# Relation-gate computation in edge preparation: row sums and bias moved from the vector engine to the scalar engine, relation table built earlier on GpSimd

A Trainium2 kernel in raw Bass, reviewed for correctness before it was run.

## The reference

~~~python
import numpy as np
import jax
import jax.numpy as jnp
def _softmax(x, axis=-1):
    return jax.nn.softmax(x, axis=axis)
def _gelu(x):
    return jax.nn.gelu(x, approximate=True)
def _silu(x):
    return jax.nn.silu(x)
def _sigmoid(x):
    return jax.nn.sigmoid(x)
def _layernorm(x, axis=-1, eps=1e-05):
    m = jnp.mean(x, axis=axis, keepdims=True)
    v = jnp.var(x, axis=axis, keepdims=True)
    return (x - m) / jnp.sqrt(v + eps)
def _scatter_add(tgt, idx, src, axis=0):
    return tgt.at[idx].add(src)
def _segment_sum(src, seg, n):
    return jax.ops.segment_sum(src, seg, n)
kernel_name = 'mk_gnn_ffn_d2_gnn_r16_77ecbb'
def setup_inputs(seed: int=0):
    np.random.seed(seed)
    _w = jnp.asarray
    def _rec_inputs():
        import jax
        import jax.numpy as jnp
        _gk = jax.random.key(seed)
        x = -0.0003713 + 1 * jax.random.normal(jax.random.fold_in(_gk, 1), (3125, 256), jnp.float32)
        _s = jax.random.randint(jax.random.fold_in(_gk, 2), (50000,), 0, 3125, jnp.int32)
        _d = jax.random.randint(jax.random.fold_in(_gk, 3), (50000,), 0, 3125, jnp.int32)
        _loop = jnp.arange(3125, dtype=jnp.int32)
        src = jnp.concatenate([_s, _d, _loop])
        dst = jnp.concatenate([_d, _s, _loop])
        _o = jnp.argsort(dst, stable=True)
        src = src[_o]
        dst = dst[_o]
        edge_type_500 = jax.random.randint(jax.random.fold_in(_gk, 12), (103125,), 0, 500, jnp.int32)
        return (x, src, dst, edge_type_500)
    x, src, dst, edge_type_500 = _rec_inputs()
    def _L0_gnn_setup():
        import jax, jax.numpy as jnp
        import numpy as np
        N, E, D, L = (3125, 100000, 256, 3)
        EPS = 1e-05
        key = jax.random.key(seed)
        ks = jax.random.split(key, 10)
        x = jax.random.normal(ks[0], (N, D), dtype=jnp.float32)
        edge_index = jax.random.randint(ks[1], (2, E), 0, N, dtype=jnp.int32)
        mask_embed = jax.random.normal(ks[2], (D,), dtype=jnp.float32)
        s = 1.0 / np.sqrt(D)
        Wl = jax.random.normal(ks[3], (L, D, D), dtype=jnp.float32) * s
        Wr = jax.random.normal(ks[4], (L, D, D), dtype=jnp.float32) * s
        b = jax.random.normal(ks[5], (L, D), dtype=jnp.float32) * 0.01
        gamma = 1.0 + 0.1 * jax.random.normal(ks[6], (L, D), dtype=jnp.float32)
        beta = 0.1 * jax.random.normal(ks[7], (L, D), dtype=jnp.float32)
        rmean = 0.1 * jax.random.normal(ks[8], (L, D), dtype=jnp.float32)
        rvar = 0.5 + jax.random.uniform(ks[9], (L, D), dtype=jnp.float32)
        return {'x': x, 'edge_index': edge_index, 'mask_embed': mask_embed, 'Wl': Wl, 'Wr': Wr, 'b': b, 'gamma': gamma, 'beta': beta, 'rmean': rmean, 'rvar': rvar}
    _L0_gnn_all = _L0_gnn_setup()
    _L0_gnn_in = {k: v for k, v in _L0_gnn_all.items() if k in ('mask_embed', 'Wl', 'Wr', 'b', 'gamma', 'beta', 'rmean', 'rvar')}
    del _L0_gnn_all
    def _L0_ffn_setup():
        import jax, jax.numpy as jnp
        import numpy as np
        B, S, H, F, E, K = (8, 256, 256, 512, 16, 2)
        EPS = 1e-05
        key = jax.random.key(seed)
        ks = jax.random.split(key, 9)
        sc = 0.02
        return {'x': jax.random.normal(ks[0], (B, S, H), dtype=jnp.float32), 'gate_w': jax.random.normal(ks[1], (H, E), dtype=jnp.float32) * sc, 'gate_b': jnp.zeros((E,), dtype=jnp.float32), 'w1': jax.random.normal(ks[2], (E, H, F), dtype=jnp.float32) * sc, 'b1': jnp.zeros((E, F), dtype=jnp.float32), 'w2': jax.random.normal(ks[3], (E, F, H), dtype=jnp.float32) * sc, 'b2': jnp.zeros((E, H), dtype=jnp.float32), 'gamma': jnp.ones((H,), dtype=jnp.float32), 'beta': jnp.zeros((H,), dtype=jnp.float32)}
    _L0_ffn_all = _L0_ffn_setup()
    _L0_ffn_in = {k: v for k, v in _L0_ffn_all.items() if k in ('gate_w', 'gate_b', 'w1', 'b1', 'w2', 'b2', 'gamma', 'beta')}
    del _L0_ffn_all
    def _L1_gnn_setup():
        import jax, jax.numpy as jnp
        import numpy as np
        G = (1.0, 1.0)
        def to_hypercomplex(x, n_blades):
            return x.reshape(*x.shape[:-1], n_blades, -1).swapaxes(-2, -1)
        def clifford_kernel_2d(w, g):
            g0, g1 = g
            k0 = jnp.concatenate([w[0], g0 * w[1], g1 * w[2], -g0 * g1 * w[3]], axis=1)
            k1 = jnp.concatenate([w[1], w[0], -g1 * w[3], g1 * w[2]], axis=1)
            k2 = jnp.concatenate([w[2], g0 * w[3], w[0], -g0 * w[1]], axis=1)
            k3 = jnp.concatenate([w[3], w[2], w[1], w[0]], axis=1)
            return jnp.concatenate([k0, k1, k2, k3], axis=0)
        def clifford_linear(x, w, b, g=G):
            N = x.shape[0]
            k = clifford_kernel_2d(w, g)
            xf = x.swapaxes(-2, -1).reshape(N, -1)
            out = xf @ k.T + b.reshape(-1)
            C_out = w.shape[1]
            return out.reshape(N, 4, C_out).swapaxes(-2, -1)
        key = jax.random.key(seed)
        ks = jax.random.split(key, 10)
        N, E, R, emb_dim = (6250, 37500, 500, 256)
        C = emb_dim // 4
        s = 0.05
        return {'h': jax.random.normal(ks[0], (N, emb_dim), jnp.float32), 'edge_index': jax.random.randint(ks[1], (2, E), 0, N, jnp.int64), 'edge_type': jax.random.randint(ks[2], (E,), 0, R, jnp.int64), 'relation_emb': jax.random.normal(ks[3], (R, emb_dim), jnp.float32), 'msg_w': jax.random.normal(ks[4], (4, C, C), jnp.float32) * s, 'msg_b': jax.random.normal(ks[5], (4, C), jnp.float32) * s, 'upd_w': jax.random.normal(ks[6], (4, C, C), jnp.float32) * s, 'upd_b': jax.random.normal(ks[7], (4, C), jnp.float32) * s, 'gate_w': jax.random.normal(ks[8], (1, emb_dim), jnp.float32) * s, 'gate_b': jax.random.normal(ks[9], (1,), jnp.float32) * s}
    _L1_gnn_all = _L1_gnn_setup()
    _L1_gnn_in = {k: v for k, v in _L1_gnn_all.items() if k in ('relation_emb', 'msg_w', 'msg_b', 'upd_w', 'upd_b', 'gate_w', 'gate_b')}
    del _L1_gnn_all
    def _L1_ffn_setup():
        import jax, jax.numpy as jnp
        import numpy as np
        TOP_K = 2
        LN_EPS = 1e-05
        key = jax.random.key(seed)
        ks = jax.random.split(key, 8)
        B, S, D, E, H = (16, 1024, 256, 8, 1024)
        x = jax.random.normal(ks[0], (B, S, D), dtype=jnp.float32)
        Wr = jax.random.normal(ks[1], (D, E), dtype=jnp.float32) * 0.1
        br = jnp.zeros((E,), dtype=jnp.float32)
        ln_g = jnp.ones((E, D), dtype=jnp.float32)
        ln_b = jnp.zeros((E, D), dtype=jnp.float32)
        W1 = jax.random.normal(ks[2], (E, D, H), dtype=jnp.float32) * (1.0 / np.sqrt(D))
        b1 = jnp.zeros((E, H), dtype=jnp.float32)
        W2 = jax.random.normal(ks[3], (E, H, D), dtype=jnp.float32) * (1.0 / np.sqrt(H))
        b2 = jnp.zeros((E, D), dtype=jnp.float32)
        return {'x': x, 'Wr': Wr, 'br': br, 'ln_g': ln_g, 'ln_b': ln_b, 'W1': W1, 'b1': b1, 'W2': W2, 'b2': b2}
    _L1_ffn_all = _L1_ffn_setup()
    _L1_ffn_in = {k: v for k, v in _L1_ffn_all.items() if k in ('Wr', 'br', 'ln_g', 'ln_b', 'W1', 'b1', 'W2', 'b2')}
    del _L1_ffn_all
    return {'x': x, 'src': src, 'dst': dst, 'edge_type_500': edge_type_500, 'L0_gnn_mask_embed': _L0_gnn_in['mask_embed'], 'L0_gnn_Wl': _L0_gnn_in['Wl'], 'L0_gnn_Wr': _L0_gnn_in['Wr'], 'L0_gnn_b': _L0_gnn_in['b'], 'L0_gnn_gamma': _L0_gnn_in['gamma'], 'L0_gnn_beta': _L0_gnn_in['beta'], 'L0_gnn_rmean': _L0_gnn_in['rmean'], 'L0_gnn_rvar': _L0_gnn_in['rvar'], 'L0_ffn_gate_w': _L0_ffn_in['gate_w'], 'L0_ffn_gate_b': _L0_ffn_in['gate_b'], 'L0_ffn_w1': _L0_ffn_in['w1'], 'L0_ffn_b1': _L0_ffn_in['b1'], 'L0_ffn_w2': _L0_ffn_in['w2'], 'L0_ffn_b2': _L0_ffn_in['b2'], 'L0_ffn_gamma': _L0_ffn_in['gamma'], 'L0_ffn_beta': _L0_ffn_in['beta'], 'L1_gnn_relation_emb': _L1_gnn_in['relation_emb'], 'L1_gnn_msg_w': _L1_gnn_in['msg_w'], 'L1_gnn_msg_b': _L1_gnn_in['msg_b'], 'L1_gnn_upd_w': _L1_gnn_in['upd_w'], 'L1_gnn_upd_b': _L1_gnn_in['upd_b'], 'L1_gnn_gate_w': _L1_gnn_in['gate_w'], 'L1_gnn_gate_b': _L1_gnn_in['gate_b'], 'L1_ffn_Wr': _L1_ffn_in['Wr'], 'L1_ffn_br': _L1_ffn_in['br'], 'L1_ffn_ln_g': _L1_ffn_in['ln_g'], 'L1_ffn_ln_b': _L1_ffn_in['ln_b'], 'L1_ffn_W1': _L1_ffn_in['W1'], 'L1_ffn_b1': _L1_ffn_in['b1'], 'L1_ffn_W2': _L1_ffn_in['W2'], 'L1_ffn_b2': _L1_ffn_in['b2']}
def reference(x, src, dst, edge_type_500, L0_gnn_mask_embed, L0_gnn_Wl, L0_gnn_Wr, L0_gnn_b, L0_gnn_gamma, L0_gnn_beta, L0_gnn_rmean, L0_gnn_rvar, L0_ffn_gate_w, L0_ffn_gate_b, L0_ffn_w1, L0_ffn_b1, L0_ffn_w2, L0_ffn_b2, L0_ffn_gamma, L0_ffn_beta, L1_gnn_relation_emb, L1_gnn_msg_w, L1_gnn_msg_b, L1_gnn_upd_w, L1_gnn_upd_b, L1_gnn_gate_w, L1_gnn_gate_b, L1_ffn_Wr, L1_ffn_br, L1_ffn_ln_g, L1_ffn_ln_b, L1_ffn_W1, L1_ffn_b1, L1_ffn_W2, L1_ffn_b2):
    import jax
    import jax.numpy as jnp
    def _L0_gnn_ref(x, edge_index, mask_embed, Wl, Wr, b, gamma, beta, rmean, rvar):
        import jax, jax.numpy as jnp
        import numpy as np
        N, E, D, L = (3125, 100000, 256, 3)
        EPS = 1e-05
        src, dst = (edge_index[0], edge_index[1])
        h = x.at[0].set(mask_embed)
        deg = jax.ops.segment_sum(jnp.ones((src.shape[0],), h.dtype), dst, num_segments=N)
        deg = jnp.maximum(deg, 1.0)[:, None]
        for i in range(L):
            agg = jax.ops.segment_sum(h[src], dst, num_segments=N) / deg
            z = agg @ Wl[i] + b[i] + h @ Wr[i]
            z = (z - rmean[i]) * jax.lax.rsqrt(rvar[i] + EPS) * gamma[i] + beta[i]
            if i != L - 1:
                z = jax.nn.relu(z)
            z = z + h
            h = z
        return h
    def _L0_ffn_ref(x, gate_w, gate_b, w1, b1, w2, b2, gamma, beta):
        import jax, jax.numpy as jnp
        import numpy as np
        B, S, H, F, E, K = (8, 256, 256, 512, 16, 2)
        EPS = 1e-05
        gate_logits = x @ gate_w + gate_b
        topk_vals, topk_idx = jax.lax.top_k(gate_logits, K)
        topk_w = jax.nn.softmax(topk_vals, axis=-1)
        h = jax.nn.relu(jnp.einsum('bsh,ehf->bsef', x, w1) + b1)
        expert_out = jnp.einsum('bsef,efh->bseh', h, w2) + b2
        sel = jnp.take_along_axis(expert_out, topk_idx[:, :, :, None], axis=2)
        moe = jnp.sum(topk_w[..., None] * sel, axis=2)
        y = x + moe
        mu = jnp.mean(y, axis=-1, keepdims=True)
        var = jnp.var(y, axis=-1, keepdims=True)
        return (y - mu) / jnp.sqrt(var + EPS) * gamma + beta
    def _L1_gnn_ref(h, edge_index, edge_type, relation_emb, msg_w, msg_b, upd_w, upd_b, gate_w, gate_b):
        import jax, jax.numpy as jnp
        import numpy as np
        G = (1.0, 1.0)
        def to_hypercomplex(x, n_blades):
            return x.reshape(*x.shape[:-1], n_blades, -1).swapaxes(-2, -1)
        def clifford_kernel_2d(w, g):
            g0, g1 = g
            k0 = jnp.concatenate([w[0], g0 * w[1], g1 * w[2], -g0 * g1 * w[3]], axis=1)
            k1 = jnp.concatenate([w[1], w[0], -g1 * w[3], g1 * w[2]], axis=1)
            k2 = jnp.concatenate([w[2], g0 * w[3], w[0], -g0 * w[1]], axis=1)
            k3 = jnp.concatenate([w[3], w[2], w[1], w[0]], axis=1)
            return jnp.concatenate([k0, k1, k2, k3], axis=0)
        def clifford_linear(x, w, b, g=G):
            N = x.shape[0]
            k = clifford_kernel_2d(w, g)
            xf = x.swapaxes(-2, -1).reshape(N, -1)
            out = xf @ k.T + b.reshape(-1)
            C_out = w.shape[1]
            return out.reshape(N, 4, C_out).swapaxes(-2, -1)
        n_blades = 4
        num_nodes = h.shape[0]
        h_hc = to_hypercomplex(h, n_blades)
        r_hc = to_hypercomplex(relation_emb, n_blades)
        src, dst = (edge_index[0], edge_index[1])
        h_src = h_hc[src]
        r_uv = r_hc[edge_type]
        m = clifford_linear(h_src * r_uv, msg_w, msg_b)
        gate = jax.nn.sigmoid(r_uv.reshape(r_uv.shape[0], -1) @ gate_w.T + gate_b)
        m = m * gate[:, :, None]
        ones = jnp.ones_like(src, dtype=jnp.float32)
        deg_src = jax.ops.segment_sum(ones, src, num_segments=num_nodes)
        deg_dst = jax.ops.segment_sum(ones, dst, num_segments=num_nodes)
        norm = jnp.maximum(deg_src[src] * deg_dst[dst], 1.0) ** (-0.5)
        m = m * norm[:, None, None]
        h_agg = jax.ops.segment_sum(m, dst, num_segments=num_nodes)
        h_out = clifford_linear(h_hc + h_agg, upd_w, upd_b)
        return h_out.reshape(num_nodes, -1)
    def _L1_ffn_ref(x, Wr, br, ln_g, ln_b, W1, b1, W2, b2):
        import jax, jax.numpy as jnp
        import numpy as np
        TOP_K = 2
        LN_EPS = 1e-05
        B, S, D = x.shape
        N = B * S
        xt = x.reshape(N, D)
        logits = xt @ Wr + br
        probs = jax.nn.softmax(logits, axis=-1)
        top_p, top_idx = jax.lax.top_k(probs, TOP_K)
        weights = top_p / top_p.sum(axis=-1, keepdims=True)
        mu = xt.mean(axis=-1, keepdims=True)
        var = ((xt - mu) ** 2).mean(axis=-1, keepdims=True)
        xn = (xt - mu) * jax.lax.rsqrt(var + LN_EPS)
        xe = xn[None, :, :] * ln_g[:, None, :] + ln_b[:, None, :]
        h = jax.nn.gelu(jnp.einsum('end,edh->enh', xe, W1) + b1[:, None, :], approximate=False)
        y = jnp.einsum('enh,ehd->end', h, W2) + b2[:, None, :]
        y_tok = jnp.transpose(y, (1, 0, 2))
        sel = jnp.take_along_axis(y_tok, top_idx[:, :, None], axis=1)
        out = (weights[:, :, None] * sel).sum(axis=1)
        return out.reshape(B, S, D)
    edge_index = jnp.stack([src, dst])
    x = x + _L0_gnn_ref(_layernorm(x, axis=-1), edge_index, L0_gnn_mask_embed, L0_gnn_Wl, L0_gnn_Wr, L0_gnn_b, L0_gnn_gamma, L0_gnn_beta, L0_gnn_rmean, L0_gnn_rvar)
    x = x + _L0_ffn_ref(_layernorm(x, axis=-1)[None], L0_ffn_gate_w, L0_ffn_gate_b, L0_ffn_w1, L0_ffn_b1, L0_ffn_w2, L0_ffn_b2, L0_ffn_gamma, L0_ffn_beta)[0]
    x = x + _L1_gnn_ref(_layernorm(x, axis=-1), edge_index, edge_type_500, L1_gnn_relation_emb, L1_gnn_msg_w, L1_gnn_msg_b, L1_gnn_upd_w, L1_gnn_upd_b, L1_gnn_gate_w, L1_gnn_gate_b)
    x = x + _L1_ffn_ref(_layernorm(x, axis=-1)[None], L1_ffn_Wr, L1_ffn_br, L1_ffn_ln_g, L1_ffn_ln_b, L1_ffn_W1, L1_ffn_b1, L1_ffn_W2, L1_ffn_b2)[0]
    return x
_drawn_inputs = setup_inputs
def setup_inputs(seed=0):
    import zlib
    import numpy as np
    out = dict(_drawn_inputs(seed))
    spreads = {'L0_ffn_gate_b': (0.0, 0.411),
     'L0_ffn_b1': (0.0, 0.8),
     'L0_ffn_b2': (0.0, 0.415),
     'L0_ffn_gamma': (1.0, 0.2),
     'L0_ffn_beta': (0.0, 0.31),
     'L1_ffn_br': (0.0, 0.479),
     'L1_ffn_ln_g': (1.0, 0.6),
     'L1_ffn_ln_b': (0.0, 0.649),
     'L1_ffn_b1': (0.0, 0.662),
     'L1_ffn_b2': (0.0, 0.456)}
    factors = {'L0_gnn_mask_embed': 4.232,
     'L0_gnn_b': 6.605,
     'L0_ffn_w1': 3.475,
     'L0_ffn_w2': 2.798,
     'L1_gnn_relation_emb': 3.69,
     'L1_gnn_msg_w': 3.619,
     'L1_gnn_msg_b': 8.0,
     'L1_gnn_upd_b': 4.011,
     'L1_gnn_gate_w': 8.0}
    for name, (base, spread) in spreads.items():
        noise = np.random.default_rng([zlib.crc32(name.encode()), seed]).standard_normal(out[name].shape)
        drawn = base * np.exp(spread * noise) if base else spread * noise
        out[name] = jnp.asarray(drawn.astype(out[name].dtype))
    for name, factor in factors.items():
        out[name] = (out[name] * factor).astype(out[name].dtype)
    return out
~~~

## The kernel before

This version passed the check below.

Parts that the change does not touch are left out, as marked.

~~~python
from contextlib import ExitStack, contextmanager
import numpy as np
import concourse.bass as bass
from concourse import mybir
ALU = mybir.AluOpType
ACT = mybir.ActivationFunctionType
AX = mybir.AxisListType
F32 = mybir.dt.float32
BF16 = mybir.dt.bfloat16
I32 = mybir.dt.int32
I16 = mybir.dt.int16
F8 = mybir.dt.float8e4
U32 = mybir.dt.uint32
P = 128
N, E, D = 3125, 103125, 256
NT = -(-N // P)
TAIL = N - (NT - 1) * P
NP = NT * P
KD = D // P
J = 5
NJ = NT // J
EPS = 1e-5
EDGE_TILES = -(-E // (4 * P)) * 4
EDGE_ROWS = EDGE_TILES * P + 1024
NOWHERE = 1 << 20
RING = 8
def groups_for(classes, size):
    return -(-((E + classes * (size - 1)) // size) // RING) * RING
G = 2
GE = G * P
GROUPS = groups_for(NT, GE)
SW = 16
STRIPS = -(-N // SW)
SPANS = 8
DEEP = 5
LARGEST = DEEP * P
CODES = NT * SW
BATCH_S, BATCHES_S = 7, 28
WIDE = 512
assert BATCH_S * BATCHES_S == STRIPS and CODES <= 512 and GROUPS <= WIDE and STRIPS <= 256
BLOCK = 2 * P
BLOCKS = EDGE_TILES * P // BLOCK
EDGES_AT = NT - 1
PARTS, PER_PART = 101, 4
EVEN = PARTS // 16 * 16
SLOTS, BANKS, LAG, HOT = 12, 6, 2, 6
HALVES, PER_HALF = 2 * BLOCKS, 2 * PER_PART
# ... lines 48 to 52 left out
RELATIONS = 500
RT = -(-RELATIONS // P)
NTP = NT
MW = NT * P
SHARES = (16, 40, 632, 120)
assert sum(SHARES) == EDGE_TILES
GW = 3 * D + 2
TURN, DENSE = 9, 14
AFTER, PER = 10, P // SW
MOST = 15
# ... lines 63 to 77 left out
class Core:
# ... lines 79 to 90 left out
    def sb(self, name, shape, dt=F32):
        return self.ctx.enter_context(self.nc.sbuf_tensor(name, shape, dt))
    def ps(self, name, shape, dt=F32):
        return self.ctx.enter_context(self.nc.psum_tensor(name, shape, dt))
    def sem(self, name):
        self.sems.append(self.ctx.enter_context(self.nc.semaphore(name)))
        return self.sems[-1]
    def pool_sem(self, name):
        return self.ctx.enter_context(self.nc.semaphore(name))
    def dram(self, name, shape, dt=F32):
        return self.nc.dram_tensor(name, shape, dt).ap()
class Arena:
    def __init__(self, room, size):
        self.room, self.size, self.at = room, size, 0
    def sb(self, name, shape, dt=F32):
# ... lines 106 to 117 left out
        return ap
def bc(ap, shape):
    return ap.to_broadcast(shape)
def constants(nc, c):
# ... lines 122 to 154 left out
def prepare_edges(nc, c, I, edges, records, r_table, relation_rows, room):
# ... lines 156 to 160 left out
    with Core(nc) as k:
        m = Arena(room, NT * MW // 4 + NT * GW // 2)
        none_rows = k.sb("none_rows", [P, 8, W1])
        wide_i = k.sb("wide_i", [P, WIDE], I32)
        rel, raw, prod = k.sb("rel", [P, RT, W1]), k.sb("rel_raw", [P, RT, D]), k.sb("rel_prod", [P, RT, D])
        gw, gb, gate = k.sb("rel_gw", [P, D]), k.sb("rel_gb", [P, 1]), k.sb("rel_gate", [P, RT])
        ed = m.sb("ed", [P, EDGE_TILES + 1, 4], I32)
        ints = m.sb("ed_ints", [P, EDGE_TILES + 1, 4], I32)
        rec = m.sb("rec", [P, EDGE_TILES, 4])
        low = m.sb("low", [P, EDGE_TILES])
        lists = m.sb("lists", [P, 2, EDGE_TILES])
        key = m.sb("key", [P, EDGE_TILES + 1], BF16)
        HITS = 14
# ... lines 174 to 184 left out
        SCAT = 8
# ... lines 186 to 190 left out
        s_edges, s_link, s_rec, s_stored, s_falls, s_fell, s_flag, s_iota, s_count, s_prefix, s_pos, s_order, s_gate = (
            k.sem(f"prep_{x}") for x in ("edges", "link", "rec", "stored", "falls", "fell", "flag", "iota", "count", "prefix",
                                         "pos", "order", "gate"))
        s_scat, s_copy, s_again = c.pool_sem("prep_scattered"), c.pool_sem("prep_copied"), c.pool_sem("prep_again")
        s_clear, s_rel_in, s_gates, s_sigmoid, s_rel, s_wide, s_none, s_alive, s_x = (k.sem(f"prep_{x}") for x in (
            "clear", "rel_in", "gates", "sigmoid", "rel", "wide", "none", "alive", "x"))
        s_zeros, s_prod, s_given, s_ints, s_lists, s_kinds = (k.sem(f"prep_{x}") for x in ("zeros", "prod", "given", "ints", "lists", "kinds"))
        with nc.Block() as block:
            @block.sync
            def _(sp):
                sp.dma_start(ed[:, 0:EDGE_TILES, :], given[0:last_row, :].rearrange(by_edge, p=P)).then_inc(s_edges, 16)
                sp.dma_start(ed[0:P - 1, EDGE_TILES, :], given[EDGE_TILES:last_row, :].rearrange(by_edge, p=P - 1)[:, 0, :])\
                    .then_inc(s_edges, 16)
                sp.dma_start(ed[P - 1:P, EDGE_TILES, :], given[last_row:last_row + 1, :]).then_inc(s_edges, 16)
                src = I["L1_gnn_relation_emb"]
                sp.dma_start(gw[:, :], row(I["L1_gnn_gate_w"].rearrange("a n -> (a n)"))).then_inc(s_rel_in, 16)
                sp.dma_start(gb[:, :], row(I["L1_gnn_gate_b"])).then_inc(s_rel_in, 16)
                sp.wait_ge(s_clear, 1)
                sp.dma_start(raw[:, 0:RT - 1, :], src[0:(RT - 1) * P, :].rearrange("(t p) d -> p t d", p=P)).then_inc(s_rel_in, 16)
                sp.dma_start(raw[0:last_rel, RT - 1, :], src[(RT - 1) * P:RELATIONS, :]).then_inc(s_rel_in, 16)
                sp.wait_ge(s_none, 1)
                sp.dma_start(relation_rows[last_row:EDGE_ROWS, :].rearrange("(p k) c -> p k c", p=P), none_rows[:, :, :]).then_inc(s_stored, 16)
                sp.wait_ge(s_rel, 1)
                sp.dma_start(r_table.rearrange("(t p) d -> p t d", p=P), rel[:, :, :]).then_inc(s_stored, 16)
                sp.wait_ge(s_lists, 1)
                sp.dma_start(c.lists.rearrange("a (p k) -> p a k", p=P), lists[:, :, :]).then_inc(s_stored, 16)
                sp.wait_ge(s_rec, 2)
                sp.dma_start(records[0:last_row, :].rearrange(by_edge, p=P), rec[:, :, :]).then_inc(s_stored, 16)
                sp.dma_start(records[last_row:EDGE_ROWS, :].rearrange(by_edge, p=P), none[:, :, :]).then_inc(s_stored, 16)
                sp.wait_ge(s_stored, 80)
            @block.scalar
            def _(act):
                act.wait_ge(s_edges, 48)
                act.dma_start(c.x[:, :, :].rearrange("p t d -> p (t d)"), I["x"]).then_inc(s_x, 16)
                act.wait_ge(s_gates, 1)
                nc.scalar.activation(gate[:, :], gate[:, :], ACT.Sigmoid).then_inc(s_sigmoid, 1)
                act.wait_ge(s_given, 1)
                nc.scalar.activation(lists[:, 0, :], ed[:, 0:EDGE_TILES, 0], ACT.Copy)
                nc.scalar.activation(lists[:, 1, :], ed[:, 0:EDGE_TILES, 1], ACT.Copy).then_inc(s_lists, 1)
                act.wait_ge(s_ints, 1)
                nc.scalar.activation(rec[:, :, 0], ints[:, 0:EDGE_TILES, 0], ACT.Copy)
                nc.scalar.activation(rec[:, :, 3], ints[:, 0:EDGE_TILES, 0], ACT.Copy, scale=-1.0)
                act.wait_ge(s_ints, 2)
                nc.scalar.activation(rec[:, :, 2], ints[:, 0:EDGE_TILES, 2], ACT.Copy).then_inc(s_rec, 1)
                act.wait_ge(s_x, 16)
            @block.tensor
            def _(pe):
                pe.wait_ge(s_falls, 1)
                nc.tensor.matmul(fell[0:1, 0:1], falls[:, 0:1], c.ones[:, 0:1], start=True, stop=True).then_inc(s_fell, 1)
                pe.wait_ge(s_count, 1)
                nc.tensor.matmul(before[:, 0:STRIPS], c.before[:, :], counts[:, 0:STRIPS], start=True, stop=True)
                nc.tensor.matmul(total[:, 0:STRIPS], c.ones[:, :], counts[:, 0:STRIPS], start=True, stop=True).then_inc(s_prefix, 1)
            @block.vector
            def _(dve):
                v, st = nc.vector, Steps(dve, s_link)
                v.memset(c.zero_b[:, :], 0.0)
                st.link(v.memset(counts[:, :], 0.0))
                dve.wait_ge(s_wide, 1)
                st.link(v.tensor_copy(c.wide_iota[:, :], wide_i[:, :]))
                dve.wait_ge(s_edges, 48)
                st.link(v.tensor_scalar(ints[:, :, 2], ed[:, :, 1], bits, None, ALU.arith_shift_right))
                st.link(v.tensor_scalar_min(key[:, :], ints[:, :, 2], float(STRIPS)))
                st.link(v.tensor_tensor(hit[:, 0, :], key[:, 0:EDGE_TILES], key[:, 1:EDGE_TILES + 1], ALU.is_gt))
                v.tensor_reduce(falls[:, :], hit[:, 0, :], AX.X, ALU.add)
                v.tensor_copy(base[:, :], key[:, 0:1])
                st.link(v.tensor_scalar(near[:, :], ints[:, EDGE_TILES - 1:EDGE_TILES, 2], float(STRIPS), None, ALU.min))
                st.link(v.tensor_tensor(near[:, :], near[:, :], base[:, :], ALU.subtract))
                st.link(v.tensor_scalar(near[:, :], near[:, :], float(SPANS - 1), None, ALU.is_gt))
                v.tensor_tensor(falls[:, :], falls[:, :], near[:, :], ALU.add).then_inc(s_falls, 1)
                v.tensor_scalar(strip_at[:, :], c.wide_iota[:, 0:STRIPS], base[:, 0:1], None, ALU.subtract)
                st.link(v.tensor_scalar(hit[:, SPANS, :], key[:, 0:EDGE_TILES], base[:, 0:1], None, ALU.subtract))
                for q in range(SPANS):
                    last = v.tensor_scalar(hit[:, q, :], hit[:, SPANS, :], float(q), 0.0, ALU.is_equal, ALU.add, accum_out=span_count[:, q:q + 1])
                st.link(last)
                for q in range(SPANS):
                    last = v.tensor_scalar(span_hit[:, q, :], strip_at[:, :], float(q), span_count[:, q:q + 1], ALU.is_equal, ALU.mult)
                st.link(last)
                st.link(v.tensor_reduce(counts[:, 0:STRIPS], span_hit[:, :, :].rearrange("p q s -> p s q"), AX.X, ALU.add))
                dve.wait_ge(s_fell, 1)
                v.tensor_scalar_min(c.flags[:, 0:1], fell[0:1, 0:1], 1.0).then_inc(s_flag, 1)
                dve.wait_ge(s_prod, 1)
                st.link(v.tensor_reduce(gate[:, :], prod[:, :, :], AX.X, ALU.add))
                v.tensor_scalar(gate[:, :], gate[:, :], gb[:, 0:1], None, ALU.add).then_inc(s_gates, 1)
                dve.wait_ge(s_zeros, 1)
                dve.wait_ge(s_flag, 1)
                unsorted = dve.value_load(c.flags[0:1, 0:1], min_val=0, max_val=1)
                with dve.If(unsorted):
                    order = Steps(dve, s_order)
                    with dve.Fori(0, STRIPS // HITS) as b, order.each(b, STRIPS // HITS, 1):
                        for q in range(HITS):
                            last = v.tensor_scalar(hit[:, q, :], key[:, 0:EDGE_TILES], c.wide_iota[:, bass.ds(b * HITS + q, 1)], 0.0,
                                                   ALU.is_equal, ALU.add, accum_out=counts[:, bass.ds(b * HITS + q, 1)])
                        order.link(last)
                    v.tensor_reduce(c.tile_counts[:, :], counts[:, :].rearrange("p (t s) -> p t s", t=NT), AX.X, ALU.add).then_inc(s_count, 1)
                    dve.wait_ge(s_prefix, 1)
                    order.link(v.tensor_copy(first[:, :], total[:, 0:STRIPS]))
                    order.link(v.tensor_tensor_scan(strip_ends[:, :], first[:, :], zeros[:, 0:STRIPS], 0.0, ALU.add, ALU.add))
                    order.link(v.tensor_tensor(strip_ends[:, :], strip_ends[:, :], first[:, :], ALU.subtract))
                    order.link(v.tensor_tensor(first[:, :], strip_ends[:, :], before[:, 0:STRIPS], ALU.add))
                    order.link(v.tensor_scalar_add(first[:, :], first[:, :], -1.0))
                    dve.wait_ge(s_iota, 1)
                    order.link(v.tensor_copy(run[:, :], pos_i[:, :]))
                    order.link(v.tensor_scalar(hit_f[:, :], key[:, 0:EDGE_TILES], float(STRIPS), None, ALU.is_equal))
                    order.link(v.tensor_tensor(pos[:, :], run[:, :], hit_f[:, :], ALU.mult))
                    with dve.Fori(0, STRIPS) as b, order.each(b, STRIPS, 4):
                        order.link(v.tensor_scalar(hit_f[:, :], key[:, 0:EDGE_TILES], c.wide_iota[:, bass.ds(b, 1)], None, ALU.is_equal))
                        order.link(v.tensor_tensor_scan(run[:, :], hit_f[:, :], zeros[:, :], 0.0, ALU.add, ALU.add))
                        order.link(v.scalar_tensor_tensor(run[:, :], run[:, :], first[:, bass.ds(b, 1)], hit_f[:, :], ALU.add, ALU.mult))
                        order.link(v.tensor_tensor(pos[:, :], pos[:, :], run[:, :], ALU.add))
                    v.tensor_copy(pos_i[:, :], pos[:, :]).then_inc(s_pos, 1)
                    dve.wait_ge(s_again, 16)
                with dve.Else():
                    v.tensor_reduce(c.tile_counts[:, :], counts[:, :].rearrange("p (t s) -> p t s", t=NT), AX.X, ALU.add).then_inc(s_count, 1)
                    dve.wait_ge(s_prefix, 1)
                v.tensor_scalar(ints[:, :, 0], ed[:, :, 0], P - 1, None, ALU.bitwise_and).then_inc(s_given, 1)
                v.tensor_scalar(ints[:, :, 2], ed[:, :, 1], bits, None, ALU.arith_shift_right).then_inc(s_ints, 1)
                v.tensor_scalar(ints[:, :, 1], ed[:, :, 0], P.bit_length() - 1, bits, ALU.arith_shift_right, ALU.logical_shift_left).then_inc(s_ints, 1)
                st.link(v.tensor_scalar(ints[:, :, 3], ed[:, :, 1], SW - 1, None, ALU.bitwise_and))
                v.scalar_tensor_tensor(rec[:, :, 1], ints[:, 0:EDGE_TILES, 1], 1.0, ints[:, 0:EDGE_TILES, 3], ALU.add, ALU.add).then_inc(s_rec, 1)
                v.tensor_reduce(c.largest[:, :], total[0:1, 0:STRIPS], AX.X, ALU.max)
                st.link(v.tensor_copy(upto[:, 0, :], total[0:1, 0:STRIPS]))
                st.link(v.tensor_tensor_scan(upto[:, 1, :], upto[:, 0, :], zeros[0:1, 0:STRIPS], 0.0, ALU.add, ALU.add))
                v.tensor_tensor(c.tab["a_start"][:, :], upto[:, 1, :], upto[:, 0, :], ALU.subtract)
            @block.gpsimd
            def _(pool):
                pool.memset(raw[:, RT - 1, :], 0.0).then_inc(s_clear, 1)
                pool.iota(wide_i[:, :], pattern=[[1, WIDE]], base=0, channel_multiplier=0).then_inc(s_wide, 1)
                pool.memset(none_rows[:, :, :], 0.0)
                pool.memset(none[:, :, :], -1.0).then_inc(s_none, 1)
                pool.memset(zeros[:, :], 0.0).then_inc(s_zeros, 1)
                pool.memset(rel[:, :, D + 1:W1], 0.0)
                pool.memset(c.alive[:, :], 1.0).then_inc(s_alive, 1)
                pool.wait_ge(s_alive, 1)
                pool.affine_select(out=c.alive[:, :], in_=c.alive[:, :], compare_op=ALU.is_gt, fill=0.0,
                                   base=TAIL, pattern=[[0, 1]], channel_multiplier=-1)
                pool.iota(pos_i[:, :], pattern=[[1, EDGE_TILES]], base=0, channel_multiplier=EDGE_TILES).then_inc(s_iota, 1)
                pool.wait_ge(s_rel_in, 64)
                pool.tensor_tensor(prod[:, :, :].rearrange("p t (b c) -> p t b c", b=4),
                                   raw[:, :, :].rearrange("p t (b c) -> p t b c", b=4),
                                   bc(gw[:, :].rearrange("p (c b) -> p b c", b=4).unsqueeze(1), [P, RT, 4, D // 4]), ALU.mult).then_inc(s_prod, 1)
                pool.wait_ge(s_flag, 1)
                unsorted = pool.value_load(c.flags[0:1, 0:1], min_val=0, max_val=1)
                pool.dma_start(edges[last_row:EDGE_ROWS, :].rearrange("(p k) c -> p (k c)", p=P),
                               given[last_row:EDGE_ROWS, :].rearrange("(p k) c -> p (k c)", p=P)).then_inc(s_copy, 16)
                with pool.If(unsorted):
                    pool.wait_ge(s_pos, 1)
                    with pool.Fori(0, EDGE_TILES // SCAT) as i:
                        pool.tensor_copy(slot_pos[:, :], pos_i[:, bass.ds(i * SCAT, SCAT)]).then_inc(s_gate, 1)
                        pool.tensor_copy(slot_edge[:, :, :], ed[:, bass.ds(i * SCAT, SCAT), :]).then_inc(s_gate, 1)
                        pool.wait_ge(s_gate, i * 4 + 2)
                        pool.sem_inc(s_gate, 1)
                        for q in range(SCAT):
                            pool.indirect_dma_start(edges, bass.IndirectOffsetOnAxis(ap=slot_pos[:, q:q + 1], axis=0),
                                                    slot_edge[:, q, :], None).then_inc(s_scat, 16)
                        pool.wait_ge(s_scat, i * (16 * SCAT) + 16 * SCAT)
                        pool.sem_inc(s_gate, 1)
                    pool.dma_start(ed[:, 0:EDGE_TILES, :], edges[0:last_row, :].rearrange(by_edge, p=P)).then_inc(s_again, 16)
                    pool.wait_ge(s_again, 16)
                with pool.Else():
                    pool.dma_start(edges[0:last_row, :].rearrange("(p k) c -> p (k c)", p=P),
                                   given[0:last_row, :].rearrange("(p k) c -> p (k c)", p=P)).then_inc(s_scat, 16)
                    pool.wait_ge(s_scat, 16)
                pool.wait_ge(s_given, 1)
                pool.tensor_copy(c.kinds[:, :], ed[:, 0:EDGE_TILES, 2]).then_inc(s_kinds, 1)
                pool.wait_ge(s_sigmoid, 1)
                pool.tensor_tensor(rel[:, :, 0:D], raw[:, :, :], bc(gate[:, :].unsqueeze(2), [P, RT, D]), ALU.mult)
                pool.tensor_copy(rel[:, :, D], gate[:, :]).then_inc(s_rel, 1)
                pool.wait_ge(s_copy, 16)
                pool.wait_ge(s_kinds, 1)
def edge_blocks(nc, c, loads, relation):
    bits = P.bit_length() - 1
    with Core(nc) as k:
        both = k.sb("eb_lists", [PARTS, 2, PER_HALF, P])
        first_i = k.sb("eb_first_i", [PARTS, 2, PER_HALF], I32)
        base = k.sb("eb_base", [PARTS, PER_HALF])
        at = k.sb("eb_at", [1, 3, EDGES_AT], I32)
        row_of = k.sb("eb_row", [1, 2, EDGES_AT])
        own = k.sb("eb_own", [PARTS, EDGES_AT])
        pick = k.sb("eb_pick", [PARTS, PER_HALF, EDGES_AT])
        n4 = k.sb("eb_n4", [PARTS, 1])
        near = k.sb("eb_near_in", [PARTS, PER_HALF, P])
        shift = k.sb("eb_shift", [P, EDGES_AT])
        col, col_i = k.sb("gt_col", [NT, 6]), k.sb("gt_col_i", [NT, 2], I32)
        ended, less = k.sb("gt_ended", [NT, GROUPS]), k.sb("gt_less", [NT, P])
        start_f = k.sb("gt_start_f", [1, GROUPS])
        src_out = k.sb("eb_src", [P, HALVES + EDGES_AT], I32)
        near_out = k.sb("eb_near", [P, HALVES + EDGES_AT])
        turned = k.ps("eb_turned", [P, 4, 512])
        spread = k.ps("eb_spread", [P, 512])
        extra = k.ps("eb_extra", [P, 512])
        s_tot, s_c, s_cum, s_u, s_groups, s_tables = (k.sem(f"gt_{x}") for x in ("tot", "c", "cum", "u", "groups", "tables"))
        s_lists, s_link, s_row, s_near, s_turn, s_spread, s_out, s_saved, s_more, s_pick = (k.sem(f"eb_{x}") for x in (
            "lists", "link", "row", "near", "turn", "spread", "out", "saved", "more", "pick"))
        work = RelationRows(nc, c, k, "re", *relation)
        with nc.Block() as block:
# ... lines 386 to 393 left out
            def _(sp):
                rows_of = c.lists.rearrange("a (n b e) -> a n b e", n=PARTS, b=PER_HALF)
                for parts in (slice(0, EVEN), slice(EVEN, PARTS)):
                    for a in range(2):
# ... lines 398 to 414 left out
            def _(dve):
# ... lines 416 to 428 left out
                st.link(v.tensor_scalar_mul(base[:, :], base[:, :], float(P)))
                v.tensor_tensor(near[:, :, :], bc(base[:, :].unsqueeze(2), [PARTS, PER_HALF, P]), both[:, 1, :, :], ALU.subtract).then_inc(s_near, 1)
                dve.wait_ge(s_spread, 1)
                st.link(v.tensor_scalar_mul(n4[:, :], spread[0:PARTS, 64:65], float(PER_HALF)))
# ... lines 433 to 505 left out
def aggregate(nc, c, name, table, width, acc, relation_rows, kernels, beside):
    used = D + 1
    total = BLOCKS + EDGES_AT // 2
    with Core(nc) as k:
# ... lines 510 to 518 left out
        with nc.Block() as block:
            @block.scalar
            def _(act):
                for kernel in kernels:
                    kernel.load(act)
                def places(n):
# ... lines 525 to 529 left out
                    act.wait_ge(s_gap, g + 1)
                    nc.scalar.activation(onehot[:, n % HOT, :, :], gap[:, n % HOT, :, :], ACT.Relu, bias=1.0, scale=-1.0).then_inc(s_oh, 1)
                for n in range(total):
                    if n == SLOTS:
# ... lines 534 to 539 left out
            def _(sp):
                for n in range(BLOCKS):
                    sp.wait_ge(s_sum, n + 2)
                    src = relation_rows[n * BLOCK:(n + 1) * BLOCK, :].rearrange("(k p) c -> p k c", p=P)
                    sp.dma_start(rel[:, n % SLOTS, :, :], src).then_inc(s_rel[n % SLOTS], 16)
                for n in range(BLOCKS, total):
                    starts = [sp.value_load(c.tab["b_start"][0:1, at:at + 1], min_val=0, max_val=EDGE_TILES * P)
                              for at in (2 * (n - BLOCKS), 2 * (n - BLOCKS) + 1)]
                    sp.wait_ge(s_sum, n + 2)
                    for t in range(2):
                        sp.dma_start(rel[:, n % SLOTS, t, :], relation_rows[bass.ds(starts[t], P), :]).then_inc(s_rel[n % SLOTS], 16)
            @block.gpsimd
            def _(pool):
# ... lines 553 to 561 left out
            def _(dve):
# ... lines 563 to 582 left out
                for n in range(total):
                    dve.wait_ge(s_rel[n % SLOTS], loads_of(n))
                    dve.wait_ge(s_rows[n % SLOTS], (n // SLOTS + 1) * 32)
                    here = rows[:, n % SLOTS, :, 0:used]
                    v.tensor_tensor(here, here, rel[:, n % SLOTS, :, 0:used], ALU.mult).then_inc(s_ready, 1)
                    add(n)
                    beside.vector(dve, v, n)
# ... lines 590 to 607 left out
def norm_and_gate(nc, c, name, ne, gate_w, gate_b, logits, xn_table, update=None, tables=()):
    PRODUCTS, LATE = 3, 2 * J
    with Core(nc) as k:
# ... lines 611 to 623 left out
        with nc.Block() as block:
            @block.sync
            def _(sp):
                sp.dma_start(gate[:, :, :], gate_w.rearrange("(k p) n -> p k n", p=P), allow_slow_non_contiguous=True).then_inc(s_gate, 16)
                sp.dma_start(gate_bias[:, :], row(gate_b)).then_inc(s_gate, 16)
                for out, src in tables:
# ... lines 630 to 677 left out
            def _(act):
                for n in range(NT + LATE + 1):
                    if update and n < NT:
                        act.wait_ge(s_at, n + 1)
                        if n >= 2:
                            act.wait_ge(s_product, n - 1)
                        nc.scalar.activation(aT[:, n % 2, :, :].rearrange("p k c -> p (k c)"), a_turns[:, n % 2, 0:D], ACT.Copy).then_inc(s_aT, 1)
                    t = n - LATE - 1
                    if 0 <= t < NT:
                        act.wait_ge(s_xt, t + 1)
                        if t >= 2:
                            act.wait_ge(s_score, t - 1)
                        nc.scalar.activation(xT[:, t % 2, :, :].rearrange("p k c -> p (k c)"), x_turns[:, t % 2, 0:D], ACT.Copy).then_inc(s_xT, 1)
                    i, at = divmod(n - (2 * J - 2), J)
                    if at == 0 and 0 <= i < NJ:
# ... lines 693 to 763 left out
def gnn0_start(nc, c, I, x_dram, room, g, z, folded, relations):
    with Core(nc) as k:
# ... lines 766 to 776 left out
        with nc.Block() as block:
# ... lines 778 to 821 left out
            def _(act):
# ... lines 823 to 826 left out
                def parts_of(t):
                    act.wait_ge(s_z, t + 1)
                    nc.scalar.activation(g[:, t, 2 * D:3 * D], dense0[:, t % 2, 0:D], ACT.Copy).then_inc(s_hi, 1)
                    act.wait_ge(s_rest, t + 1)
                    nc.scalar.activation(g[:, t, 0:D], rest[:, :], ACT.Copy).then_inc(s_q1, 1)
                for t in range(NT):
                    act.wait_ge(s_turn, t + 1)
                    if t >= 2:
                        act.wait_ge(s_z, t - 1)
                    nc.scalar.activation(hT[:, t % 2, :, :].rearrange("p k c -> p (k c)"), turns[:, t % 2, 0:D], ACT.Copy).then_inc(s_hT, 1)
                    if t:
                        parts_of(t - 1)
# ... lines 839 to 879 left out
def matrix_and_layers(nc, c, records, m, ga, gb, x1, zh, folded, x_dram, relation):
# ... lines 881 to 883 left out
    with Core(nc) as k:
        Q, R, OWN, BANKS = 4, BATCH_S, DEEP - 2, 3
# ... lines 886 to 927 left out
        with nc.Block() as block:
# ... lines 929 to 1053 left out
            def _(act):
                def places(n):
# ... lines 1056 to 1063 left out
                    act.wait_ge(s_gap, n + 1)
                    nc.scalar.activation(at[:, n % 2, OWN:DEEP, :], gap[:, n % 2, :, :], ACT.Relu, bias=1.0, scale=-1.0).then_inc(s_at, 1)
                def keep(n):
                    act.wait_ge(s_strip, n + 1)
                    nc.scalar.activation(m[:, :, n * SW:(n + 1) * SW],
                                         strips[:, n % BANKS, 0:CODES].rearrange("p (t w) -> p t w", w=SW), ACT.Copy, saturate=False).then_inc(s_m, 1)
                def turned(n):
                    act.wait_ge(s_turn, n + 1)
                    if n >= 2:
                        act.wait_ge(s_z, n - 1)
                    nc.scalar.activation(hT[:, n % 2, :, :].rearrange("p k c -> p (k c)"), turns[:, n % 2, :], ACT.Copy).then_inc(s_hT, 1)
                def high(n):
                    act.wait_ge(s_z, n + 1)
                    nc.scalar.activation(g[1 - n // NT][:, n % NT, 2 * D:3 * D], dense[:, n % 2, 0:D], ACT.Copy).then_inc(s_hi, 1)
                def middle(n):
                    act.wait_ge(s_rest, n + 1)
                    nc.scalar.activation(g[1 - n // NT][:, n % NT, 0:D], rest[:, :], ACT.Copy).then_inc(s_q1, 1)
                for n in range(steps + PER):
                    if n < STRIPS:
# ... lines 1083 to 1090 left out
                for n in range(NT - 1, 2 * NT):
# ... lines 1092 to 1095 left out
                    if d >= 0:
                        nc.scalar.activation(junk[:, :], m[:, d, :], ACT.Copy, accum_out=c.deg[:, 0, d:d + 1], saturate=False).then_inc(s_count, 1)
                        act.wait_ge(s_count, 2 * d + 1)
                        nc.scalar.activation(junk[:, :], m[:, d, :], ACT.Relu, bias=minus[:, 0:1], accum_out=above[:, d:d + 1], saturate=False)\
# ... lines 1100 to 1102 left out
            def _(dve):
                v, st = nc.vector, Steps(dve, s_link)
                def onehots(n):
                    b, own = divmod(n, R)
                    q = b % Q
                    if own == 0:
                        dve.wait_ge(s_rec[q], 16 * R * (b // Q + 1))
                        ids = strip_ids[:, b * R:(b + 1) * R].unsqueeze(2)
                        v.tensor_tensor(code[:, q, 0, :, :], rec[:, q, :, :, 2], bc(ids, [P, R, DEEP]), ALU.is_equal).then_inc(s_code, 1)
                        dve.wait_ge(s_code, 2 * b + 1)
                        v.tensor_tensor(code[:, q, 1, :, :], code[:, q, 0, :, :], rec[:, q, :, :, 1], ALU.mult).then_inc(s_code, 1)
# ... lines 1114 to 1187 left out
class RelationRows:
# ... lines 1189 to 1217 left out
    def stored(self, engine):
        for n in range(self.RING):
            engine.wait_ge(self.s_out[n], 16 * ((self.pairs - n + self.RING - 1) // self.RING))
def gnn0(nc, c, I, edges, r_table, relation_rows, gb, tables):
    h_tables = [c.dram(f"h_table{q}", [NTP * P, D]) for q in range(2)]
    x1 = c.dram("x1", [NTP * P, D])
# ... lines 1224 to 1411 left out
def feed_forward(nc, c, name, ne, nf, tiles, softmax_first, logits, w1, b1, w2, b2, norm, act_fn, relation, weight, slot, xn_table, ys, out):
    FC, Q, Y = nf // P, 4, 4 if out is not None else 2
    BF = 512 // P
    HB = FC // BF
    BEFORE = 12
    wide = [P, NT, ne]
    with Core(nc) as k:
# ... lines 1419 to 1476 left out
        with nc.Block() as block:
# ... lines 1478 to 1604 left out
            def _(act):
# ... lines 1606 to 1608 left out
                for q in range(2):
                    act.wait_ge(s_tiles, q + 1)
                    nc.scalar.activation(named[:, q, :, 1, :], tile_hit[:, q, :, :], ACT.Copy, scale=c.lane[:, 0:1]).then_inc(s_named, 1)
                if not softmax_first:
                    act.wait_ge(s_a, 1)
# ... lines 1614 to 1616 left out
                with act.Fori(0, tiles // 2) as i:
                    for s in range(2):
# ... lines 1619 to 1629 left out
                        for f in range(FC):
                            if f % BF == 0:
                                act.wait_ge(s_h, t * HB + f // BF + 1 + 2 * HB)
                            nc.scalar.activation(hT[:, s, f, :], pH[s][:, f * P:(f + 1) * P], act_fn,
                                                 bias=b1s[:, bass.ds(e, 1), f]).then_inc(s_hT, 1)
            @block.vector
            def _(dve):
# ... lines 1637 to 1682 left out
                for q in range(2):
                    hits = [P, NT, tiles]
                    v.tensor_tensor(tile_hit[:, q, :, :], bc(c.iota_b[:, 1:tiles + 1].unsqueeze(1), hits),
                                    bc(split[:, 1, q, :].unsqueeze(2), hits), ALU.is_equal).then_inc(s_tiles, 1)
                    v.tensor_tensor(low_hit[:, q, :, :], bc(c.iota_b[:, 0:P].unsqueeze(1), [P, NT, P]),
                                    bc(split[:, 0, q, :].unsqueeze(2), [P, NT, P]), ALU.is_equal)
                    dve.wait_ge(s_tiles, q + 1)
                    v.tensor_tensor(named[:, q, :, 0, :], tile_hit[:, q, :, :], bc(c.iota_b[:, 0:NT].unsqueeze(2), hits), ALU.mult).then_inc(s_hits, 1)
                st.link(v.tensor_tensor(done[:, :, :], bc(c.iota[0:1, 0:tiles].unsqueeze(2), [1, tiles, ne]),
                                        bc(per[0:1, 3, :].unsqueeze(1), [1, tiles, ne]), ALU.is_ge))
# ... lines 1693 to 1828 left out
def combine_and_norm(nc, c, name, I, ys, weight, slot, xn, h_table):
    with Core(nc) as k:
# ... lines 1831 to 1842 left out
        with nc.Block() as block:
# ... lines 1844 to 1858 left out
            def _(act):
# ... lines 1860 to 1865 left out
                def normalise(i):
                    act.wait_ge(s_down1, i + 1)
                    for j in range(J):
                        t = i * J + j
                        nc.scalar.activation(y[:, t, :], y[:, t, :], ACT.Identity, bias=down[:, 0, j:j + 1], scale=rstd[:, 0, j:j + 1]).then_inc(s_even, 1)
                def next_rows(i):
                    act.wait_ge(s_down2, i + 1)
# ... lines 1873 to 1878 left out
                    for j in range(J):
                        t = i * J + j
                        nc.scalar.activation(c.h[:, t, :], c.x[:, t, :], ACT.Identity, bias=down[:, 1, j:j + 1], scale=rstd[:, 1, j:j + 1]).then_inc(s_h, 1)
                act.wait_ge(s_clip, 1)
                nc.scalar.activation(clip[:, :, :], clip[:, :, :], ACT.Sqrt).then_inc(s_root, 1)
# ... lines 1884 to 1959 left out
class Clifford:
    def __init__(self, nc, k, name, w, bias, out, bias_out, split):
        self.nc, self.w, self.bias, self.out, self.bias_out, self.split = nc, w, bias, out, bias_out, split
        self.raw = k.sb(f"{name}_raw", [P, KD, 4, D // 4])
# ... lines 1964 to 1967 left out
    TABLE = ((0, 1, 2, -3), (1, 0, -3, 2), (2, 3, 0, -1), (3, 2, 1, 0))
    def load(self, act):
        C, raw, table = D // 4, self.raw, self.TABLE
        for bo in range(4):
            for bi in range(4):
                at = (bi % 2) * C
                act.dma_start(raw[at:at + C, bi // 2, bo, :], self.w[abs(table[bo][bi])]).then_inc(self.s_load, 16)
        act.dma_start(self.raw_b[:, :], row(self.bias)).then_inc(self.s_load, 16)
    def order_blades(self, act):
        C, raw, table = D // 4, self.raw, self.TABLE
# ... lines 1978 to 1986 left out
class Beside:
    TABLES, FIRST, EVERY = 2 * SLOTS, 4 * SLOTS, 14
# ... lines 1989 to 2000 left out
    def tensor(self, pe, n):
# ... lines 2002 to 2026 left out
        if (t := self.tile(n, 0)) is not None:
# ... lines 2028 to 2031 left out
        if (t := self.tile(n, 5)) is not None:
# ... lines 2033 to 2037 left out
    def scalar(self, act, n):
        nc = self.nc
        if n == self.TABLES + 4:
            act.wait_ge(self.s_turn, 1)
            nc.scalar.activation(self.wT[:, :, :].rearrange("p m d -> p (m d)"), self.turns[:, :], ACT.Copy).then_inc(self.s_turned, 1)
        if n == self.TABLES + 12:
            act.wait_ge(self.s_turn, 2)
            nc.scalar.activation(self.hT[:, :, :].rearrange("p m c -> p (m c)"), self.turns[:, 0:D], ACT.Copy).then_inc(self.s_turned, 1)
        if (t := self.tile(n, 4)) is not None:
            act.wait_ge(self.s_turn, t + 3)
            act.wait_ge(self.s_result, t + 2)
            nc.scalar.activation(self.hT[:, :, :].rearrange("p m c -> p (m c)"), self.turns[:, 0:D], ACT.Copy).then_inc(self.s_turned, 1)
    def vector(self, dve, v, n):
        if n == self.TABLES + 9:
# ... lines 2052 to 2056 left out
        if (t := self.tile(n, 9)) is not None:
# ... lines 2058 to 2125 left out
def kernel(**inputs):
# ... lines 2127 to 2152 left out
    args = {n: nc.dram_tensor(f"in_{n}", a.shape, mybir.dt.from_np(a.dtype), kind="ExternalInput").ap() for n, a in arrays.items()}
    out = nc.dram_tensor("out_0", (N, D), F32, kind="ExternalOutput").ap()
# ... lines 2155 to 2158 left out
~~~

## The change

From `prod` on, the relation gates are now computed entirely on the scalar engine. Four `Copy` activations sum the rows of `prod` through `accum_out` into the columns of `gate`, and the bias `gb` is folded into the `Sigmoid` activation. This takes two operations and two waits off the busy vector stream. GpSimd then builds `rel` before the sort branch, so the relation table can be stored sooner.

~~~diff
--- before.py
+++ after.py
@@ -221,10 +221,14 @@
             @block.scalar
             def _(act):
                 act.wait_ge(s_edges, 48)
                 act.dma_start(c.x[:, :, :].rearrange("p t d -> p (t d)"), I["x"]).then_inc(s_x, 16)
+                act.wait_ge(s_prod, 1)
+                for t in range(RT):
+                    last = nc.scalar.activation(lists[:, 0, 0:D], prod[:, t, :], ACT.Copy, accum_out=gate[:, t:t + 1])
+                last.then_inc(s_gates, 1)
                 act.wait_ge(s_gates, 1)
-                nc.scalar.activation(gate[:, :], gate[:, :], ACT.Sigmoid).then_inc(s_sigmoid, 1)
+                nc.scalar.activation(gate[:, :], gate[:, :], ACT.Sigmoid, bias=gb[:, 0:1]).then_inc(s_sigmoid, 1)
                 act.wait_ge(s_given, 1)
                 nc.scalar.activation(lists[:, 0, :], ed[:, 0:EDGE_TILES, 0], ACT.Copy)
                 nc.scalar.activation(lists[:, 1, :], ed[:, 0:EDGE_TILES, 1], ACT.Copy).then_inc(s_lists, 1)
                 act.wait_ge(s_ints, 1)
@@ -267,11 +271,8 @@
                 st.link(last)
                 st.link(v.tensor_reduce(counts[:, 0:STRIPS], span_hit[:, :, :].rearrange("p q s -> p s q"), AX.X, ALU.add))
                 dve.wait_ge(s_fell, 1)
                 v.tensor_scalar_min(c.flags[:, 0:1], fell[0:1, 0:1], 1.0).then_inc(s_flag, 1)
-                dve.wait_ge(s_prod, 1)
-                st.link(v.tensor_reduce(gate[:, :], prod[:, :, :], AX.X, ALU.add))
-                v.tensor_scalar(gate[:, :], gate[:, :], gb[:, 0:1], None, ALU.add).then_inc(s_gates, 1)
                 dve.wait_ge(s_zeros, 1)
                 dve.wait_ge(s_flag, 1)
                 unsorted = dve.value_load(c.flags[0:1, 0:1], min_val=0, max_val=1)
                 with dve.If(unsorted):
@@ -327,8 +328,11 @@
                 pool.wait_ge(s_rel_in, 64)
                 pool.tensor_tensor(prod[:, :, :].rearrange("p t (b c) -> p t b c", b=4),
                                    raw[:, :, :].rearrange("p t (b c) -> p t b c", b=4),
                                    bc(gw[:, :].rearrange("p (c b) -> p b c", b=4).unsqueeze(1), [P, RT, 4, D // 4]), ALU.mult).then_inc(s_prod, 1)
+                pool.wait_ge(s_sigmoid, 1)
+                pool.tensor_tensor(rel[:, :, 0:D], raw[:, :, :], bc(gate[:, :].unsqueeze(2), [P, RT, D]), ALU.mult)
+                pool.tensor_copy(rel[:, :, D], gate[:, :]).then_inc(s_rel, 1)
                 pool.wait_ge(s_flag, 1)
                 unsorted = pool.value_load(c.flags[0:1, 0:1], min_val=0, max_val=1)
                 pool.dma_start(edges[last_row:EDGE_ROWS, :].rearrange("(p k) c -> p (k c)", p=P),
                                given[last_row:EDGE_ROWS, :].rearrange("(p k) c -> p (k c)", p=P)).then_inc(s_copy, 16)
@@ -351,11 +355,8 @@
                                    given[0:last_row, :].rearrange("(p k) c -> p (k c)", p=P)).then_inc(s_scat, 16)
                     pool.wait_ge(s_scat, 16)
                 pool.wait_ge(s_given, 1)
                 pool.tensor_copy(c.kinds[:, :], ed[:, 0:EDGE_TILES, 2]).then_inc(s_kinds, 1)
-                pool.wait_ge(s_sigmoid, 1)
-                pool.tensor_tensor(rel[:, :, 0:D], raw[:, :, :], bc(gate[:, :].unsqueeze(2), [P, RT, D]), ALU.mult)
-                pool.tensor_copy(rel[:, :, D], gate[:, :]).then_inc(s_rel, 1)
                 pool.wait_ge(s_copy, 16)
                 pool.wait_ge(s_kinds, 1)
 def edge_blocks(nc, c, loads, relation):
     bits = P.bit_length() - 1
~~~

## The check

The check is the build for the chip, then a run in the instruction-level simulator with its race detector on. The run must end, and the outputs must be finite and agree with the reference within bounds. The ways it can end:

A. it passes
B. a data race: two accesses to the same memory (SBUF, PSUM or DRAM) that nothing orders, a PSUM bank conflict among them
C. a semaphore race: a wait that different increments can meet, or an increment or clear that is not ordered with a wait and can change what the wait sees
D. deadlock or hang: instructions wait on each other for ever, whether the build finds the cycle, the simulator stops, or the run times out
E. NaN or inf turns up in an output or on the way
F. wrong values: finite, but they differ from the reference by more than the check allows
G. a read of memory that was never written or still holds another tile's data, or an access out of bounds
H. the build refuses the kernel: no space, an operand or instruction that the hardware rules do not allow, or a check of the builder such as low-precision accumulation
I. the chip stops the program with an error

## The review, before the run

**Semaphore counts.** `s_gates` now has one increment, on the last of the RT = 4 activations, and one wait, `act.wait_ge(s_gates, 1)`. `s_prod` still has one increment from GpSimd, and its waiter moves from the vector engine to ACT. `s_sigmoid` and `s_rel` keep one increment and one wait each. No wait can be met by a different increment.

**Deadlock.** GpSimd now blocks on `s_sigmoid` before `s_flag`. The Sigmoid needs `s_edges` at 48, which comes from SP loads with no wait in front of them. It also needs `s_prod`, which GpSimd raises earlier in its own stream. `s_prod` needs `s_rel_in` at 64: four loads of 16, two of them behind `s_clear`, GpSimd's first instruction. Nothing in this chain waits for the vector engine. `s_iota` and `s_zeros` are raised before the new wait, and `s_again` comes after it. There is no cycle.

**`gb` and `prod` on ACT.** ACT does not wait for `s_rel_in`. GpSimd waits for all 64 before the multiply that raises `s_prod`, so the order is transitive. The old vector code relied on the same chain.

**`gate`.** The accumulators go to four disjoint columns. The Sigmoid reads them after the last one has signalled, and GpSimd reads after `s_sigmoid`. This leans on in-order completion, as `st.link(last)` does after the SPANS loop. `Copy` with `accum_out` already appears for `c.deg`, so the form is legal and should overwrite, needing no memset of `gate`.

**Shapes and numerics.** EDGE_TILES is 808, so `lists[:, 0, 0:D]` takes 256 of 808 fp32 columns and fits. The rows of `raw` past relation 499 are zeroed, so their gates are finite. Summing 256 fp32 terms on ACT and adding the bias inside the Sigmoid differs only in rounding.

**`rel` and `raw`.** Moving the GpSimd multiply up introduces no new writer. `raw` is complete at `s_rel_in` 64, and the `rel` columns written by the earlier memset are disjoint. SP stores after `s_rel`.

**The scratch output, the place of least trust.** All four activations write the same bytes: `last = nc.scalar.activation(lists[:, 0, 0:D], prod[:, t, :], ACT.Copy, accum_out=gate[:, t:t + 1])`. Only the fourth carries an increment, and no wait stands between t = 0 and 1, 1 and 2, or 2 and 3. The values are discarded, but these are three write-after-write pairs on 256 columns of all partitions. Issue order does not replace a semaphore when the detector treats an engine as a pipeline. The Trainium skill's page on VectorE perf modes states that even the drain between operations does not make a same-engine dependency safe. Its measurement is of read-after-write on that engine, so it supports the point only indirectly.

The rest of the kernel shows how throwaway outputs are handled. In `matrix_and_layers`, two ACT instructions write `junk[:, :]` with separate accumulators, and `act.wait_ge(s_count, 2 * d + 1)` stands between them. The second reads only `m` and `minus` in the lines shown, so the shared `junk` is the visible reason for that wait. The vector loops give each accumulation its own slice, `hit[:, q, :]`, 8 or 14 of them, and link the last before reuse. That space would be wasted if overlapping writes on one engine were accepted. The new loop has neither separate slices nor a wait.

The final write of `lists[:, 0, :]` comes after `s_gates`, so that later pair is ordered. Only the pairs inside the loop are open. If the detector accepts in-order writes on one engine, nothing else found here would fail.

Chances: A 0.21, B 0.68, C 0.01, D 0.01, E 0.02, F 0.02, G 0.02, H 0.02, I 0.01.

Forecast: B

## The result

The version failed with a data race.

~~~text
RaceCondition: Single-core race (core 0)
WRITE(matrix_and_parts0) without proper synchronization with prior op WRITE(matrix_and_parts0) which is Activation instruction #2, but this WRITE is only synchronized with Activation instructions through #0.
Prior Instruction I-126 : ACT Activation wait:S[prep_prod]>=1 out=[dt.float32@matrix_and_parts0_set+10512:[[29625, 128], [1, 256]], dt.float32@rel_gate_set:[[4, 128], [1, 1]]] in=[dt.float32@rel_prod_set:[[1024, 128], [1, 256]], 0, 1, 0] func=ActivationFunctionType.Copy 
Current Instruction I-127 : ACT Activation out=[dt.float32@matrix_and_parts0_set+10512:[[29625, 128], [1, 256]], dt.float32@rel_gate_set+1:[[4, 128], [1, 1]]] in=[dt.float32@rel_prod_set+256:[[1024, 128], [1, 256]], 0, 1, 0] func=ActivationFunctionType.Copy 
~~~

## The repair

A later version passed the same check. Against the failing version:

~~~diff
--- before.py
+++ after.py
@@ -218,19 +218,19 @@
                 sp.dma_start(records[0:last_row, :].rearrange(by_edge, p=P), rec[:, :, :]).then_inc(s_stored, 16)
                 sp.dma_start(records[last_row:EDGE_ROWS, :].rearrange(by_edge, p=P), none[:, :, :]).then_inc(s_stored, 16)
                 sp.wait_ge(s_stored, 80)
             @block.scalar
             def _(act):
                 act.wait_ge(s_edges, 48)
                 act.dma_start(c.x[:, :, :].rearrange("p t d -> p (t d)"), I["x"]).then_inc(s_x, 16)
                 act.wait_ge(s_prod, 1)
                 for t in range(RT):
-                    last = nc.scalar.activation(lists[:, 0, 0:D], prod[:, t, :], ACT.Copy, accum_out=gate[:, t:t + 1])
+                    last = nc.scalar.activation(lists[:, t // 2, t % 2 * D:t % 2 * D + D], prod[:, t, :], ACT.Copy, accum_out=gate[:, t:t + 1])
                 last.then_inc(s_gates, 1)
                 act.wait_ge(s_gates, 1)
                 nc.scalar.activation(gate[:, :], gate[:, :], ACT.Sigmoid, bias=gb[:, 0:1]).then_inc(s_sigmoid, 1)
                 act.wait_ge(s_given, 1)
                 nc.scalar.activation(lists[:, 0, :], ed[:, 0:EDGE_TILES, 0], ACT.Copy)
                 nc.scalar.activation(lists[:, 1, :], ed[:, 0:EDGE_TILES, 1], ACT.Copy).then_inc(s_lists, 1)
                 act.wait_ge(s_ints, 1)
                 nc.scalar.activation(rec[:, :, 0], ints[:, 0:EDGE_TILES, 0], ACT.Copy)
                 nc.scalar.activation(rec[:, :, 3], ints[:, 0:EDGE_TILES, 0], ACT.Copy, scale=-1.0)
~~~

## Why

The fault is the loop the change adds to the scalar engine's block:

`last = nc.scalar.activation(lists[:, 0, 0:D], prod[:, t, :], ACT.Copy, accum_out=gate[:, t:t + 1])`

Only the accumulator column and the input depend on `t`. The main output is `lists[:, 0, 0:D]` on every one of the RT = 4 trips. `last.then_inc(s_gates, 1)` puts an increment on the fourth instruction alone, and there is no wait inside the loop. Four writes to the same 256 columns on all 128 partitions are therefore issued with no semaphore between them.

The message can be matched to the code by counting.

- **The buffer.** `m` is an arena of NT * MW // 4 + NT * GW // 2 = 20000 + 9625 = 29625 elements per partition, which is the printed row step. With EDGE_TILES = 808, the tiles `ed`, `ints`, `rec` and `low` take 3236 + 3236 + 3232 + 808 = 10512 elements. `lists` starts there, and `+10512` with `[1, 256]` is `lists[:, 0, 0:D]`.
- **The instructions.** I-126 reads `rel_prod_set` from its start and writes the first column of `rel_gate_set`, so it is trip t = 0. It also carries `wait:S[prep_prod]>=1`. I-127 reads at `+256`, one D further on, and writes `rel_gate_set+1`, so it is trip t = 1. It carries no wait.
- **The complaint.** Both write the same bytes. I-127 counts as synchronized only with Activation instructions "through #0", while I-126 is #2. Being issued after I-126 on the same engine does not count as order for the detector.

The accumulator outputs do not collide, since each trip has its own column of `gate`. The Sigmoid comes after `act.wait_ge(s_gates, 1)`. The discarded elementwise output is the only conflict named.

The repair changes one expression. The output becomes `lists[:, t // 2, t % 2 * D:t % 2 * D + D]`. For t = 0 to 3 this gives row 0 columns 0–255, row 0 columns 256–511, row 1 columns 0–255 and row 1 columns 256–511. Each row has 808 columns, so all four slices fit, and no two overlap. There is then no write-after-write pair left inside the loop.

This cures the conflict rather than hiding it, because the shared bytes are gone. It adds no wait, so the four activations can still run back to back. The later copies into `lists[:, 0, :]` and `lists[:, 1, :]` do overlap the scratch slices, but they come after `act.wait_ge(s_gates, 1)`. The passing run shows that the detector takes one increment on the fourth activation to cover the three before it.

The rest of the change stays as it was in the passing version: the earlier `rel` build on GpSimd, the bias inside the Sigmoid, and the removed vector lines. None of them has to do with the fault.

The report names only the pair t = 0 and t = 1. That the other pairs would be refused too follows from the code, not from the message. An increment and a wait on every trip should also satisfy the detector, at the cost of serialising the activations (not run).

## On a chip

The code gives no sign of harm from this pair: nothing shown reads the scratch values, `gate` is written in separate columns, and both rows of `lists` are wholly rewritten after the `s_gates` wait and before SP stores them. The order in which the four writes land among themselves therefore does not affect any result in the code shown, provided all four have landed before the rewriting. This rests on the code; no chip run is shown.

## The review in hindsight

The forecast was right. The deciding step was to ignore that the output is discarded and ask which bytes it occupies on each trip: "All four activations write the same bytes". The review then used the kernel's own habits as evidence. `junk[:, :]` in `matrix_and_layers` has `act.wait_ge(s_count, 2 * d + 1)` between its two writers, and the vector loops give each accumulation its own slice, `hit[:, q, :]`.

Two small flaws remain. The review counts "three write-after-write pairs", which are only the consecutive ones; four unordered writes to one place make six pairs. It also says of the skill's measurement that it "is of read-after-write on that engine". The same passage records a ScalarE accumulator output read stale by the next operation, which bears on the wait before the Sigmoid, although the stale read there was through a `scale` operand and is still not a write-after-write.

## What to carry to other kernels

When a reduction through `accum_out` is put in a loop, the elementwise output is a real write even if nothing reads it. Check that each trip has its own slice, or that a wait that covers the earlier trip's write, or an explicit drain, stands between two trips that share one. In this report, issue order on the scalar engine did not count as synchronization for the race detector. In the repaired version, with disjoint slices on the scalar engine, the detector accepted a single increment on the last instruction; on another engine, check the completion order first.
